# A change to a kernel

A Trainium2 kernel in raw Bass. Each change is traced through the code before it is run; then its result is given, and at the end why.

## The inputs

From the reference program:

~~~python
kernel_name = 'mk_decoder_postln_d2_seqx_r8_53abc7'
~~~

The reference program's inputs, by name, type and shape:

~~~text
x: float32 [32, 64, 256]
ctx_2048: float32 [32, 64, 256]
L0_attn_Wq: float32 [256, 256]
L0_attn_Wk: float32 [256, 256]
L0_attn_Wv: float32 [256, 256]
L0_attn_Wo: float32 [256, 256]
L0_attn_gamma: float32 [16]
L0_attn_beta: float32 [16]
L0_xattn_q_w: float32 [256, 256]
L0_xattn_q_b: float32 [256]
L0_xattn_k_w: float32 [256, 256]
L0_xattn_k_b: float32 [256]
L0_xattn_v_w: float32 [256, 256]
L0_xattn_v_b: float32 [256]
L0_xattn_k_img_w: float32 [256, 256]
L0_xattn_k_img_b: float32 [256]
L0_xattn_v_img_w: float32 [256, 256]
L0_xattn_v_img_b: float32 [256]
L0_xattn_o_w: float32 [256, 256]
L0_xattn_o_b: float32 [256]
L0_xattn_norm_q_w: float32 [256]
L0_xattn_norm_k_w: float32 [256]
L0_xattn_norm_k_img_w: float32 [256]
L0_ffn_Wg: float32 [16, 256]
L0_ffn_W1: float32 [16, 176, 256]
L0_ffn_W3: float32 [16, 176, 256]
L0_ffn_W2: float32 [16, 256, 176]
L0_ffn_Ws1: float32 [352, 256]
L0_ffn_Ws3: float32 [352, 256]
L0_ffn_Ws2: float32 [256, 352]
L1_attn_Wq: float32 [256, 256]
L1_attn_Wk: float32 [256, 64]
L1_attn_Wv: float32 [256, 64]
L1_attn_Wo: float32 [256, 256]
L1_xattn_Wq: float32 [256, 256]
L1_xattn_Wk: float32 [256, 256]
L1_xattn_Wv: float32 [256, 256]
L1_ffn_rw1: float32 [256, 128]
L1_ffn_rw2: float32 [128, 8]
L1_ffn_w1: float32 [8, 256, 1024]
L1_ffn_b1: float32 [8, 1024]
L1_ffn_w2: float32 [8, 1024, 256]
L1_ffn_b2: float32 [8, 256]
~~~

## The kernel

This version passes the check below. Parts that the changes do not touch are left out, as marked.

~~~python
import concourse.bass as bass
from concourse import mybir
from contextlib import ExitStack
import numpy as np
F32 = mybir.dt.float32
U32 = mybir.dt.uint32
ACT = mybir.ActivationFunctionType
ALU = mybir.AluOpType
AX = mybir.AxisListType.X
BATCH, SEQ, DIM = 32, 64, 256
TOKENS = BATCH * SEQ
P = 128
TILES = TOKENS // P
# ... lines 14 to 16 left out
KC = DIM // P
# ... lines 18 to 22 left out
E1, I1, TOP1 = 8, 1024, 2
# ... lines 24 to 27 left out
class Event:
# ... lines 29 to 35 left out
    def prime(self, engine):
        engine.sem_inc(self.sem, self.per * self.step)
# ... lines 38 to 41 left out
        self.sem, self.per, self.k = es.enter_context(nc.semaphore(name)), per, 0
# ... lines 43 to 49 left out
    def __init__(self, sem, k=0):
        self.sem, self.k = sem, k
# ... lines 52 to 57 left out
class Ring:
# ... lines 59 to 78 left out
    def skip(self, engine, count, g, first, end):
        a, b = self.at[first] if first else 0, self.at[end] if end else len(self.uses)
        before, n = (sum(count is self.full or self.emptied[e] is count for _, e in part)
                     for part in (self.uses[:a], self.uses[a:b]))
# ... lines 83 to 86 left out
        engine.sem_inc(count.sem, n)
# ... lines 88 to 99 left out
def settle(engine, passed):
    engine.sem_inc(passed, 1)
# ... lines 102 to 104 left out
    last = max(lag for _, lag in stages)
# ... lines 106 to 135 left out
def core_pe(nc, pe, g, c, ring, still, masked, S, OB, weights, turned, values, O, OT, ident, out_product,
            fill=None):
    hc = c.h // KC
    for step in range(TG + c.lag + 2):
        if step < TG:
            t = step
            for b in range(c.nb):
# ... lines 143 to 151 left out
                m, lo = divmod(8 * b, hc)
# ... lines 153 to 212 left out
        to = O[:, t % 2, :].rearrange("p (s j d) -> p j s d", s=2, d=c.d)
    else:
        to = O[:, t % 2, :].rearrange("p (j s d) -> p j s d", s=2, d=c.d)
# ... lines 216 to 229 left out
def mask_bank(nc, act, dst, src, hm, c, b, which):
    m, lo = divmod(8 * b, c.h // KC)
    for h in which:
        to, x, mask = dst[:, m, :, lo + h, :], src[:, m, :].rearrange("p (s q) -> p s q", s=GSEQ), hm[:, lo + h:lo + h + 1]
# ... lines 234 to 246 left out
    def __init__(self, es, nc, fx, x, continues=None):
        self.fx = fx
# ... lines 249 to 259 left out
    def root(self, nc, pool, g, t, mv, rs, neghalf, chain, of=0):
# ... lines 261 to 281 left out
def softmax_act(nc, act, g, c, ring, S, W, WT, OT, scale, empty=None):
    for step in range(TG + c.lag + 1):
        if step < TG:
            for b in range(2):
                act.wait_ge(c.s_used.sem, c.s_used.at(g, 2 * step + b))
                part = W[:, step % 2, 8 * b:8 * b + 8, :]
                nc.scalar.activation(part, part, ACT.Exp, scale=scale).then_inc(c.p_ready.sem, 1)
# ... lines 289 to 305 left out
        last = nc.tensor.transpose(ring.bank(name)[:, m * P:(m + 1) * P], src, ident[:])
# ... lines 307 to 310 left out
        last = nc.tensor.matmul(dst, stills[i], movings[i], start=i == 0, stop=i == n - 1)
# ... lines 312 to 314 left out
def layer0(nc, es, io, fx):
    PJ, SB, OB = fx.PJ, fx.SB, fx.OB
# ... lines 317 to 319 left out
    fx.linear_core, fx.softmax_core = la, xa
# ... lines 321 to 329 left out
    ahead = [((n, t), e) for n, e in (("la_qk", "D"), ("xa_k", "D"), ("la_v", "A")) for t in range(TG)]
# ... lines 331 to 353 left out
    fx.norms = (ln1, ln2)
# ... lines 355 to 357 left out
    with ExitStack() as mem:
        def sb(name, shape):
            return mem.enter_context(nc.sbuf_tensor("l0_" + name, shape, F32))
# ... lines 361 to 374 left out
        W, WT = sb("W", [P, 2, H16, SEQ]), sb("WT", [P, 2, H16 // 2, P])
# ... lines 376 to 389 left out
        with nc.Block() as block:
            @block.sync
            def _(sp):
# ... lines 393 to 418 left out
                for dst, done, n in ((fx.xs[SHARED * TOKENS:, :], fx.slots_zeroed, fx.NS0),
                                     (fx.xs1[TOKENS:, :], fx.slots_zeroed1, fx.NS1)):
                    sp.dma_start(dst.rearrange("(n p) d -> p n d", p=P),
                                 fx.zeros[:].unsqueeze(1).broadcast_to([P, n, DIM])).then_inc(done, 16)
            @block.gpsimd
            def _(pool):
# ... lines 425 to 427 left out
                for a in range(2):
                    half = slice(a * SEQ, (a + 1) * SEQ)
# ... lines 430 to 456 left out
            def _(act):
# ... lines 458 to 460 left out
                def inputs(g):
# ... lines 462 to 467 left out
                    for t in range(TG):
                        name = ("la_v", t)
                        ring.wait_full(act, g - 1, name)
                        for s in range(PER):
                            half = slice(s * SEQ, (s + 1) * SEQ)
# ... lines 473 to 479 left out
                def group(g):
# ... lines 481 to 484 left out
                    for step in range(TG + la.lag + 2):
                        if step < TG:
                            for b in range(la.nb):
                                act.wait_ge(la.s_used.sem, la.s_used.at(g, step * la.nb + b))
                                part = W[:, step % 2, 8 * b:8 * b + 8, :]
                                nc.scalar.activation(part, part, ACT.Square, scale=0.25).then_inc(la.p_ready.sem, 1)
# ... lines 491 to 532 left out
            def _(dve):
# ... lines 534 to 547 left out
                def inputs(g, chain, at):
                    for t in range(TG):
                        name = ("la_qk", t)
                        ring.wait_full(dve, g - 1, name)
                        nc.vector.tensor_tensor(QB[:, t, :].rearrange("p (n o) -> p n o", o=P),
                                                ring.bank(name)[:].rearrange("p (n o) -> p n o", o=P),
                                                cb[:].unsqueeze(1).broadcast_to([P, 4, P]),
                                                ALU.add).then_inc(emptied["D"].sem, 1)
# ... lines 556 to 559 left out
                    for t in range(TG):
                        name = ("xa_k", t)
                        ring.wait_full(dve, g - 1, name)
                        nc.vector.tensor_tensor(QB2[:, t, DIM:2 * DIM], ring.bank(name)[:, 0:DIM], kb[:],
                                                ALU.add).then_inc(emptied["D"].sem, 1)
# ... lines 565 to 573 left out
                def group(g):
                    def residual(name, t, old, norm):
                        ring.wait_full(dve, g, (name, t))
                        nc.vector.tensor_tensor(X[:, t, :], ring.bank((name, t))[:, 0:DIM], old,
                                                ALU.add).then_inc(emptied["D"].sem, 1)
# ... lines 579 to 582 left out
                    for step in range(TG + la.lag + 3):
# ... lines 584 to 590 left out
                        for name, t in la.fillers.get(step, []):
                            bank = ring.bank((name, t))
                            if name == "xa_v":
                                ring.wait_full(dve, g, (name, t))
                                for a in range(2):
                                    half = slice(a * SEQ, (a + 1) * SEQ)
# ... lines 597 to 617 left out
                    for n, t in xq_steps:
                        if n == "xa_q":
                            ring.wait_full(dve, g, (n, t))
                            nc.vector.tensor_tensor(QB2[:, t, 0:DIM], ring.bank((n, t))[:, 0:DIM], qb[:],
                                                    ALU.add).then_inc(emptied["D"].sem, 1)
# ... lines 623 to 772 left out
class Route:
    def __init__(self, es, nc, mem, kept, x, e, k, groups, slot_tiles, first_tile,
# ... lines 775 to 777 left out
        sb = lambda n, shape, dt=F32: mem.enter_context(nc.sbuf_tensor(x + n, shape, dt))
# ... lines 779 to 795 left out
        self.texp = sb("texp", [P, first_tile + slot_tiles], I32)
        sem = lambda n: es.enter_context(nc.semaphore(x + n))
        self.shifted, self.exped = sem("shifted"), sem("exped")
        self.counted = sem("counted")
        self.placed = sem("placed")
# ... lines 801 to 818 left out
    def on_dve(self, nc, dve, logits, tri, last_first, thresholds, tile_row, rank_bank, total_bank):
# ... lines 820 to 897 left out
        v.tensor_copy(self.texp[:, self.first_tile:], self.texpf[:]).then_inc(self.placed, 1)
PEEL = 8
def tile_pipeline(engine, step, n, split=0, at_split=None):
# ... lines 901 to 910 left out
def follows(ahead, k):
    return ahead is None or ahead >= k
def moe0(nc, es, io, fx):
# ... lines 914 to 916 left out
    with ExitStack() as mem:
        def sb(name, shape, dt=F32):
            return mem.enter_context(nc.sbuf_tensor("m0_" + name, shape, dt))
        def sem(name):
            return es.enter_context(nc.semaphore("m0_" + name))
# ... lines 922 to 924 left out
        XG, XGT = sb("XG", [P, 4, DIM]), sb("XGT", [P, 2, KC * P])
        SG, H, HT = sb("SG", [P, 2, I0]), sb("H", [P, 2, I0]), sb("HT", [P, 2, 2, P])
# ... lines 927 to 929 left out
        BT, BH, BU, BY = fx.PJ, fx.SB[0:2], fx.SB[2:4], fx.OB
# ... lines 931 to 934 left out
        u_full, gate, h_done = sem("u_full"), sem("gate"), sem("h_done")
        ht_full, ht_used = sem("ht_full"), sem("ht_used")
        y_full, y_used = sem("y_full"), sem("y_used")
        stored = [sem(f"stored{b}") for b in range(2)]
        with nc.Block() as block:
            @block.sync
            def _(sp):
                for b in range(2):
                    sp.sem_inc(stored[b], 16)
                def load(j, b):
                    sp.wait_ge(t_full, j + 1)
                    sp.dma_start(XG[:, b, :], fx.xs[bass.ds(j * P, P), :]).then_inc(ld_x[b], 16)
# ... lines 947 to 950 left out
                sp.dma_start(W2A[:, E0:EALL, :], io["w2"][0:P, E0:EALL, :]).then_inc(ld_sh, 16)
                sp.dma_start(W2B[0:KI, E0:EALL, :], io["w2"][P:I0, E0:EALL, :]).then_inc(ld_sh, 16)
# ... lines 953 to 955 left out
                sp.dma_start(W2A[:, 0:E0, :], io["w2"][0:P, 0:E0, :]).then_inc(ld_w, 16)
                sp.dma_start(W2B[0:KI, 0:E0, :], io["w2"][P:I0, 0:E0, :]).then_inc(ld_w, 16)
                for j in range(4, 7):
                    load(j, j % 4)
                def step(j, b, ahead):
# ... lines 961 to 963 left out
                    sp.dma_start(fx.ys[bass.ds(j * P, P), :], Y[:, b % 2, :]).then_inc(stored[b % 2], 16)
# ... lines 965 to 968 left out
            def _(pool):
                pool.wait_ge(ld_xd, 16)
                pool.wait_ge(fx.slots_zeroed, 16)
                pool.wait_ge(r.placed, 1)
# ... lines 973 to 978 left out
            def _(act):
                r.on_act(nc, act)
                def rows(j, b):
                    act.wait_ge(t_full, j + 5)
                    nc.scalar.activation(XGT[:, b % 2, :], BT[b % 2][:, 0:KC * P], ACT.Copy).then_inc(t_used, 1)
                def silu(j, b):
                    act.wait_ge(u_full, j + 1)
                    nc.scalar.activation(SG[:, b % 2, :], BU[b % 2][:, 0:I0], ACT.Silu).then_inc(gate, 1)
                def turned_product(j, b):
                    act.wait_ge(ht_full, j + 1)
                    nc.scalar.activation(HT[:, b % 2, 0, :], BH[b % 2][:, 0:P], ACT.Copy)
                    nc.scalar.activation(HT[0:KI, b % 2, 1, :], BH[b % 2][0:KI, P:2 * P], ACT.Copy).then_inc(ht_used, 1)
# ... lines 991 to 1005 left out
            def _(dve):
# ... lines 1007 to 1009 left out
                r.on_dve(nc, dve, fx.LG[:], fx.tri[:], fx.last_first[:, 0:E0], fx.thresholds[:], fx.tile_row[:], BH[0], BH[1])
                def product(j, b):
                    dve.wait_ge(gate, j + 1)
                    nc.vector.tensor_tensor(H[:, b % 2, :], BU[b % 2][:, I0:IW], SG[:, b % 2, :],
                                            ALU.mult).then_inc(h_done, 1)
                def step(j, b, ahead):
                    if follows(ahead, 2):
# ... lines 1017 to 1024 left out
            def _(pe):
                pe.sem_inc(t_full, 4)
                r.on_pe(nc, pe, fx.before, fx.ones, BH[0], BH[1])
                def expert(j):
                    return pe.value_load(r.texp[0:1, bass.ds(j, 1)], min_val=0, max_val=EALL - 1)
                def rows(j, b):
                    pe.wait_ge(ld_x[b], 4 * (j - b) + 16)
                    for m in range(KC):
                        last = nc.tensor.transpose(BT[b % 2][:, m * P:(m + 1) * P], XG[:, b, m * P:(m + 1) * P],
                                                   fx.ident[:])
                    last.then_inc(t_full, 1)
                def gate_up(j, b):
                    e = expert(j)
                    pe.wait_ge(t_used, j + 1)
                    for m in range(KC):
                        last = nc.tensor.matmul(BU[b % 2][:, 0:IW], XGT[:, b % 2, m * P:(m + 1) * P],
                                                W13[:, m, bass.ds(e, 1), :], start=m == 0, stop=m == KC - 1)
                    last.then_inc(u_full, 1)
                def turn_product(j, b):
                    pe.wait_ge(h_done, j + 1)
                    nc.tensor.transpose(BH[b % 2][:, 0:P], H[:, b % 2, 0:P], fx.ident[:])
                    nc.tensor.transpose(BH[b % 2][0:KI, P:2 * P], H[:, b % 2, P:I0], fx.ident[:]).then_inc(ht_full, 1)
                def step(j, b, ahead):
                    if follows(ahead, 3):
                        rows(j + 3, (b + 3) % 4)
                    if follows(ahead, 2):
                        gate_up(j + 2, b + 2)
                    if follows(ahead, 1):
                        turn_product(j + 1, b + 1)
                    e = expert(j)
                    if not follows(ahead, 2):
                        pe.wait_ge(y_used, j - 1)
                    pe.wait_ge(ht_used, j + 1)
                    nc.tensor.matmul(BY[b % 2][:, 0:DIM], HT[:, b % 2, 0, :], W2A[:, bass.ds(e, 1), :],
                                     start=True, stop=False)
                    nc.tensor.matmul(BY[b % 2][:, 0:DIM], HT[0:KI, b % 2, 1, :], W2B[0:KI, bass.ds(e, 1), :],
                                     start=False, stop=True).then_inc(y_full, 1)
                def routed():
                    pe.wait_ge(r.placed, 1)
# ... lines 1064 to 1073 left out
def layer1(nc, es, io, fx):
    PJ, SB, OB = fx.PJ, fx.SB, fx.OB
# ... lines 1076 to 1107 left out
    with ExitStack() as mem:
        def sb(name, shape, dt=F32):
            return mem.enter_context(nc.sbuf_tensor("l1_" + name, shape, dt))
        wq, wk, wv, wo = sb("wq", [P, KC, DIM]), sb("wk", [P, KC, DIM]), sb("wv", [P, KC, SEQ]), sb("wo", [P, KC, DIM])
        xwq, xwkv = sb("xwq", [P, KC, DIM]), sb("xwkv", [P, KC, 2 * DIM])
        rw1, rw2 = sb("rw1", [P, KC, P]), sb("rw2", [P, E1])
# ... lines 1114 to 1122 left out
        W, WT = sb("W", [P, 2, H32, SEQ]), sb("WT", [P, 2, H16 // 2, P])
        VS, VX = sb("VS", [P, TG, PER, 8, 2 * 17]), sb("VX", [P, TG, H32, 2 * 9])
        O, OT, HR = sb("O", [P, 2, DIM]), sb("OT", [P, KC, GTOK]), sb("HR", [P, GTOK])
        SS, R = sb("SS", [P, 2, TG, H32]), sb("R", [P, 2, TG, H32])
# ... lines 1127 to 1132 left out
        with nc.Block() as block:
            @block.sync
            def _(sp):
# ... lines 1136 to 1139 left out
                with sp.Fori(0, GROUPS) as g:
                    ring.wait_filled_before(sp, g, ("xb_v", TG - 1))
                    sp.dma_start(CT[:], io["cT"][:, bass.ds(g * GTOK, GTOK)].rearrange(
                        "(m p) t -> p m t", p=P)).then_inc(ld_c.sem, 16)
                    sp.wait_ge(combined.sem, combined.at(g, -1))
                    for dst, src, first in ((XIN[:], fx.xs, 0), (SH[:, 0], fx.ys, 0), (SH[:, 1], fx.ys, TOKENS)):
                        sp.dma_start(dst, src[bass.ds(g * GTOK + first, GTOK), :].rearrange(
                            "(t p) d -> p t d", p=P)).then_inc(ld_r.sem, 16)
            @block.gpsimd
            def _(pool):
                def gather(g):
                    pool.wait_ge(combined.sem, combined.at(g, -1))
                    nc.gpsimd.tensor_copy(slots[:], fx.pos0[:, bass.ds(g * TG, TG), :]).then_inc(slots_read.sem, 1)
                    pool.wait_ge(slots_read.sem, slots_read.at(g, 0))
                    settle(pool, fx.pool_passed)
                    for t in range(TG):
                        for k in range(TOP0):
                            pool.indirect_dma_start(
                                out=GA[:, t, k, :], out_offset=None, in_=fx.ys,
                                in_offset=bass.IndirectOffsetOnAxis(ap=slots[:, t, k:k + 1], axis=0),
# ... lines 1160 to 1167 left out
                for a in range(2):
                    half = slice(a * SEQ, (a + 1) * SEQ)
                    nc.gpsimd.memset(VS[half, :, :, :, a * 17 + 16:a * 17 + 17].rearrange(
                        "p t s j o -> p (t s) j o"), 1.0)
                    last = nc.gpsimd.memset(VX[half, :, :, a * 9 + 8:a * 9 + 9], 1.0)
# ... lines 1173 to 1189 left out
            def _(act):
# ... lines 1191 to 1193 left out
                with act.Fori(0, GROUPS) as g:
# ... lines 1195 to 1199 left out
                    def empty(name, t):
# ... lines 1201 to 1203 left out
                        for s in range(PER):
                            half = slice(s * SEQ, (s + 1) * SEQ)
                            last = nc.scalar.activation(VX[half, t, :, s * 9:s * 9 + 8],
                                                        heads(ring.bank((name, t))[half, 0:DIM], H32), ACT.Copy)
# ... lines 1208 to 1216 left out
                    for t in range(TG):
                        name = ("sa_v", t)
                        ring.wait_full(act, g, name)
                        for a in range(2):
                            half = slice(a * SEQ, (a + 1) * SEQ)
                            last = nc.scalar.activation(
                                VS[half, t, :, :, a * 17:a * 17 + 16].rearrange("p s (v i) d -> p (s v) i d", i=2),
                                ring.bank(name)[half, 0:PER * SEQ].rearrange("p (v d) -> p v d", d=16).unsqueeze(
                                    2).broadcast_to([SEQ, PER * 4, 2, 16]), ACT.Copy)
# ... lines 1226 to 1252 left out
                    act.dma_start(fx.xs1[bass.ds(g * GTOK, GTOK), :].rearrange(
                        "(t p) d -> p t d", p=P), X[:]).then_inc(kept_x.sem, 16)
                    ring.wait_full(act, g, ("r1_h", 0))
                    nc.scalar.activation(HR[:], ring.bank(("r1_h", 0))[:], ACT.Gelu).then_inc(emptied["A"].sem, 1)
                act.wait_ge(kept_x.sem, 16 * (GROUPS + 1))
            @block.vector
            def _(dve):
                emptied["D"].prime(dve)
                combined.prime(dve)
                def combine(g, chain, at):
                    chain.link(dve, at, nc.vector.tensor_scalar(weight[:], fx.wt0[:, bass.ds(g * TG, TG), :],
                                                                1.0, None, ALU.mult))
                    dve.wait_ge(ld_r.sem, ld_r.at(g, 0))
                    chain.link(dve, at, nc.vector.tensor_tensor(XN[:], XIN[:], SH[:, 0], ALU.add))
                    chain.link(dve, at, nc.vector.tensor_tensor(XN[:], XN[:], SH[:, 1], ALU.add))
                    dve.wait_ge(gathered.sem, gathered.at(g, TG - 1))
                    for k in range(TOP0):
                        for t in range(TG):
                            last = nc.vector.scalar_tensor_tensor(out=XN[:, t, :], in0=GA[:, t, k, :],
                                                                  scalar=weight[:, t, k:k + 1], in1=XN[:, t, :],
                                                                  op0=ALU.mult, op1=ALU.add)
# ... lines 1274 to 1279 left out
                def group(g, more):
                    def residual(name, t, norm, order):
# ... lines 1282 to 1285 left out
                        nc.vector.tensor_tensor(x, y, x, ALU.add).then_inc(emptied["D"].sem, 1)
                        ring.wait_emptied(dve, g, (name, t))
                        norm.moments(nc, dve, g, t, X[:, t, :], st, mv, dve_chain)
                    def head_sums(n, name, squares):
                        for t in range(TG):
                            ring.wait_emptied(dve, g, (name, t))
                            last = nc.vector.tensor_reduce(SS[:, n, t, :], heads(squares[:, t, :], H32), AX, ALU.add)
# ... lines 1293 to 1314 left out
                    for n, values, done in ((0, QN, qn), (1, KN, kn)):
                        for t in range(TG):
                            nc.vector.tensor_tensor(heads(values[:, t, :], H32), heads(values[:, t, :], H32),
                                                    R[:, n, t, :].unsqueeze(2).broadcast_to([P, H32, D32]),
# ... lines 1319 to 1332 left out
                    nc.vector.tensor_scalar(fx.LG1[:, bass.ds(g * TG, TG), :],
                                            ring.bank(name)[:, 0:TG * E1].rearrange("p (t e) -> p t e", e=E1),
# ... lines 1335 to 1342 left out
            def _(pe):
                full.prime(pe)
                pe.wait_ge(ld_n, NLOADS + 16)
                with pe.Fori(0, GROUPS) as g:
# ... lines 1347 to 1349 left out
                    def turn_rows(name, t, done, src):
                        ring.before_fill(pe, g, (name, t))
                        pe.wait_ge(done.sem, done.at(g, t))
                        turn(nc, pe, g, ring, (name, t), [src[:, t, m * P:(m + 1) * P] for m in range(KC)], fx.ident)
# ... lines 1354 to 1369 left out
                    def context(name, t):
                        if (name, t) == ("xb_k", 0):
                            pe.wait_ge(ld_c.sem, ld_c.at(g, 0))
                        lo = DIM if name == "xb_v" else 0
                        fill(name, t, chunks(CT, t), [xwkv[:, m, lo:lo + DIM] for m in range(KC)], DIM)
                    def out_sa(bank, t):
                        return product(nc, bank[:, 0:DIM], chunks(OT, t), [wo[:, m, :] for m in range(KC)])
                    core_pe(nc, pe, g, sa, ring, QKT[:, 0:KC], KM, SB, OB, WS, WT, VS, O, OT, fx.ident, out_sa,
# ... lines 1378 to 1388 left out
                    def out_xb(bank, t):
                        for a in range(2):
                            last = nc.tensor.transpose(bank[:, a * P:(a + 1) * P], OT[:, a, t * P:(t + 1) * P],
                                                       fx.ident[:])
                        return last
                    core_pe(nc, pe, g, xb, ring, KT, QM, SB, OB, W, None, VX, O, OT, fx.ident, out_xb)
# ... lines 1395 to 1397 left out
                    fill("r1_h", 0, [rw1[:, m, :] for m in range(KC)], [XT[:, m, :] for m in range(KC)], GTOK)
                    name = ("r1_logit", 0)
                    ring.before_fill(pe, g, name)
                    ring.wait_emptied(pe, g, ("r1_h", 0))
                    for t in range(TG):
                        last = nc.tensor.matmul(ring.bank(name)[:, t * E1:(t + 1) * E1], HR[:, t * P:(t + 1) * P],
                                                rw2[:], start=True, stop=True)
                    last.then_inc(full.sem, 1)
# ... lines 1406 to 1412 stand in the diff
        def sem(name):
            return es.enter_context(nc.semaphore("m1_" + name))
        AC, ZB = keep("AC", [P, TILES, E2]), keep("ZB", [P, DIM])
        z_done = sem("z_done")
        with ExitStack() as mem:
# ... lines 1418 to 1429 stand in the diff
                at[0] += n
# ... lines 1431 to 1452 stand in the diff
                @block.sync
                def _(sp):
                    for b in range(2):
                        sp.sem_inc(stored[b], 16)
                    for dst, src in ((b1T, io["b1T"]), (eye, io["eye"])):
# ... lines 1458 to 1483 stand in the diff
                    for b in range(2):
                        sp.wait_ge(stored[b], 16 + 8 * NS)
                @block.gpsimd
                def _(pool):
                    pool.wait_ge(ld_xd, 16)
                    pool.wait_ge(fx.slots_zeroed1, 16)
                    pool.wait_ge(r.placed, 1)
                    for t in range(TILES):
                        for k in range(TOP1):
# ... lines 1493 to 1518 stand in the diff
                    dve.wait_ge(ld_s, 48)
# ... lines 1520 to 1526 stand in the diff
                    do(dve, nc.vector.tensor_reduce(
                        used[:], BU[1][:, 0:TOP1 * TILES * E1].rearrange("p (k t e) -> p k e t", k=TOP1, t=TILES), AX,
                        ALU.max))
                    do(dve, nc.vector.tensor_scalar(used[:], used[:], 0.0, None, ALU.is_gt))
                    for k in range(TOP1):
                        weight = r.wt[:, :, k].unsqueeze(2).broadcast_to([P, TILES, E1])
                        for lo, x, op in ((0, used[:, k].unsqueeze(1).broadcast_to([P, TILES, E1]), ALU.add),
                                          (E1, r.hot[:, k], ALU.subtract)):
                            out = AC[:, :, lo:lo + E1]
                            if k == 0 and op == ALU.add:
                                do(dve, nc.vector.tensor_tensor(out, x, weight, ALU.mult))
                                continue
                            do(dve, nc.vector.tensor_tensor(term[:], x, weight, ALU.mult))
                            if k == 0:
                                do(dve, nc.vector.tensor_scalar(out, term[:], -1.0, None, ALU.mult))
                            else:
                                do(dve, nc.vector.tensor_tensor(out, out, term[:], op))
                    def expert(j):
                        return dve.value_load(r.texp[0:1, bass.ds(j, 1)], min_val=0, max_val=E1 - 1)
# ... lines 1546 to 1555 stand in the diff
                        dve.wait_ge(y_full, j + 1)
                        dve.wait_ge(stored[b % 2], 8 * (j + (2 - b % 2)))
                        nc.vector.tensor_copy(Y[:, b % 2, :], BY[b % 2][:, 0:DIM]).then_inc(y_used, 1)
                    dve.wait_ge(z_full, 1)
                    nc.vector.tensor_tensor(ZB[0:E2, :], BY[1][0:E2, 0:DIM], b2[0:E2, :], ALU.add).then_inc(z_done, 1)
                    bias(0, 0)
                    tile_pipeline(dve, step, NS)
# ... lines 1563 to 1568 stand in the diff
                    pe.wait_ge(z_parts, 1)
                    for e in range(E1):
                        pe.wait_ge(ld_w2[e], 16)
                        for c in range(CH):
                            last = nc.tensor.matmul(BY[1][0:E2, 0:DIM], GB[:, e, c, :], w2[:, e, c, :],
                                                    start=e == 0 and c == 0, stop=e == E1 - 1 and c == CH - 1)
                    last.then_inc(z_full, 1)
                    pe.wait_ge(z_done, 1)
                    pe.wait_ge(r.placed, 1)
                    def expert(j):
                        return pe.value_load(r.texp[0:1, bass.ds(j, 1)], min_val=0, max_val=E1 - 1)
                    def rows(j, b):
                        pe.wait_ge(ld_x[b], 4 * (j - b) + 16)
                        for m in range(KC):
                            last = nc.tensor.transpose(BT[b % 2][:, m * P:(m + 1) * P],
# ... lines 1584 to 1612 stand in the diff
                        last.then_inc(y_full, 1)
                    rows(0, 0)
                    rows(1, 1)
                    up(0, 0)
                    tile_pipeline(pe, step, NS)
        PAIRS, AHEAD = TILES // 2, 4
        gathered = [sem(f"gathered{i}") for i in range(AHEAD)]
        ld_xd = sem("ld_x_again")
        ac_full, ac_used = sem("ac_full"), sem("ac_used")
# ... lines 1622 to 1627 left out
        with ExitStack() as mem:
            def sb(name, shape):
                return mem.enter_context(nc.sbuf_tensor("fin_" + name, shape, F32))
# ... lines 1631 to 1635 left out
            with nc.Block() as block:
                @block.gpsimd
                def _(pool):
                    for p in range(PAIRS):
                        if p >= AHEAD:
                            pool.wait_ge(gathered[p % AHEAD], 32 * TOP1 * (p // AHEAD))
                        for t in range(2 * p, 2 * p + 2):
                            for k in range(TOP1):
                                pool.indirect_dma_start(
                                    out=GA[:, t, k, :], out_offset=None, in_=fx.ys1,
                                    in_offset=bass.IndirectOffsetOnAxis(ap=fx.pos1[:, t, k:k + 1], axis=0),
# ... lines 1647 to 1656 left out
                def _(act):
                    for g in range(GROUPS):
                        act.wait_ge(ac_full, g + 1)
                        nc.scalar.activation(ACT_T[0:E2, g, :], turned_banks[g][0:E2, :], ACT.Copy).then_inc(ac_used, 1)
# ... lines 1661 to 1665 left out
                def _(dve):
# ... lines 1667 to 1674 left out
                    for p in range(PAIRS):
                        dve.wait_ge(rest_full, p // 2 + 1)
                        do(dve, nc.vector.tensor_tensor(X[:, pair(p)], banks[p][:].rearrange("p (t d) -> p t d", t=2),
                                                        X[:, pair(p)], ALU.add))
                        dve.wait_ge(gathered[p % AHEAD], 32 * TOP1 * (p // AHEAD + 1))
                        for k in range(TOP1):
                            for t in range(2 * p, 2 * p + 2):
                                last = nc.vector.scalar_tensor_tensor(
                                    out=X[:, t, :], in0=GA[:, t, k, :], scalar=fx.wt1[:, t, k:k + 1], in1=X[:, t, :],
                                    op0=ALU.mult, op1=ALU.add)
# ... lines 1685 to 1695 left out
                def _(pe):
                    for g in range(GROUPS):
                        for t in range(TG):
                            last = nc.tensor.transpose(turned_banks[g][0:E2, t * P:(t + 1) * P],
                                                       AC[:, g * TG + t, :], fx.ident[:])
                        last.then_inc(ac_full, 1)
                    for g in range(GROUPS):
                        pe.wait_ge(ac_used, max(g + 1, min(2 * g - 1, GROUPS)))
                        for t in range(TG):
                            last = nc.tensor.matmul(banks[2 * g + t // 2][:, t % 2 * DIM:(t % 2 + 1) * DIM],
                                                    ACT_T[0:E2, g, t * P:(t + 1) * P], ZB[0:E2, :], start=True, stop=True)
# ... lines 1707 to 1709 left out
def decoder(nc, io):
    es = ExitStack()
    with es:
        fx = Fixed()
        def sb(name, shape):
            return es.enter_context(nc.sbuf_tensor(name, shape, F32))
        banks = [es.enter_context(nc.psum_tensor(f"bank{i}", [P, 512], F32)) for i in range(8)]
        fx.PJ, fx.SB, fx.OB = banks[0:2], banks[2:6], banks[6:8]
        fx.ident, fx.ones = sb("ident", [P, P]), sb("ones", [P, P])
        fx.cmask = sb("cmask", [P, SEQ])
        fx.cneg = sb("cneg", [P, SEQ])
        fx.hm16 = sb("hm16", [P, 8])
        fx.hm8 = sb("hm8", [P, 16])
        fx.neghalf, fx.epsln, fx.epsrms = sb("neghalf", [P, 1]), sb("epsln", [P, 1]), sb("epsrms", [P, 1])
        fx.NS0 = -(-((TOKENS * TOP0 + E0 * (P - 1)) // P) // 4) * 4
        fx.NS1 = -(-((TOKENS * TOP1 + E1 * (P - 1)) // P) // 4) * 4
        rows = SHARED * TOKENS + fx.NS0 * P
        fx.xs, fx.ys = (nc.dram_tensor(n, (rows, DIM), F32).ap() for n in ("xs", "ys"))
        fx.xs1, fx.ys1 = (nc.dram_tensor(n, (rows, DIM), F32).ap() for n, rows in
                          (("xs1", TOKENS + fx.NS1 * P), ("ys1", fx.NS1 * P)))
        fx.tri = sb("tri", [P, NGRP, NGRP])
        fx.last_first = sb("last_first", [P, E0])
        fx.before = sb("before", [P, P])
        fx.thresholds = sb("thresholds", [P, TILES])
        fx.tile_row = sb("tile_row", [P, fx.NS0])
        fx.zeros = sb("zeros", [P, DIM])
        fx.slots_zeroed = es.enter_context(nc.semaphore("slots_zeroed"))
        fx.slots_zeroed1 = es.enter_context(nc.semaphore("slots_zeroed1"))
        fx.LG, fx.LG1 = sb("LG", [P, TILES, E0]), sb("LG1", [P, TILES, E1])
        (fx.pos0, fx.wt0), (fx.pos1, fx.wt1) = (
            (es.enter_context(nc.sbuf_tensor(n + "pos", [P, TILES, k], U32)), sb(n + "wt", [P, TILES, k]))
            for n, k in (("r0_", TOP0), ("r1_", TOP1)))
        fx.ready = es.enter_context(nc.semaphore("constants"))
        fx.READY = 15 * 16
        fx.dve_passed, fx.pool_passed = (es.enter_context(nc.semaphore(n)) for n in ("dve_passed", "pool_passed"))
        with nc.Block() as block:
            @block.scalar
            def _(act):
                for dst, src in ((fx.ident, io["ident"]), (fx.ones, io["ones"]), (fx.cmask, io["cmask"]), (fx.cneg, io["cneg"]),
# ... lines 1749 to 1757 left out
def layouts(a):
    f = np.float32
    ar = {}
    x, c = a["x"].reshape(TOKENS, DIM), a["ctx_2048"].reshape(TOKENS, DIM)
    ar["x"], ar["xT"], ar["cT"] = x, x.T, c.T
    ar["la_wq"], ar["la_wk"], ar["la_wv"] = a["L0_attn_Wq"], a["L0_attn_Wk"], a["L0_attn_Wv"].T
    ar["la_wo"] = a["L0_attn_Wo"].T.reshape(8, 2, 16, DIM).transpose(1, 0, 2, 3).reshape(DIM, DIM)
    ar["gb"] = np.stack([np.tile(a["L0_attn_gamma"], 8), np.tile(a["L0_attn_beta"], 8)], 1)
    ar["xa_wq"], ar["xa_wk"], ar["xa_wo"] = a["L0_xattn_q_w"].T, a["L0_xattn_k_img_w"].T, a["L0_xattn_o_w"].T
    ar["xa_wv"] = a["L0_xattn_v_img_w"].T.reshape(DIM, 8, 2, 16).transpose(0, 2, 1, 3).reshape(DIM, DIM)
    vb = a["L0_xattn_v_img_b"].reshape(8, 2, 16).transpose(1, 0, 2).reshape(2, 1, P)
    ar["vb"] = np.tile(vb, (1, SEQ, 1)).reshape(P, P)
    for n, k in (("qb", "q_b"), ("kb", "k_img_b"), ("ob", "o_b"), ("nq", "norm_q_w"), ("nk", "norm_k_img_w")):
        ar[n] = np.tile(a["L0_xattn_" + k][None, :], (P, 1))
    ar["wg"] = a["L0_ffn_Wg"].T
    p, q = np.arange(P)[:, None], np.arange(SEQ)[None, :]
    ar["ident"], ar["ones"] = np.eye(P, dtype=f), np.ones((P, P), f)
    ar["cmask"] = (p % SEQ <= q).astype(f)
    ar["cneg"] = np.where(q <= p % SEQ, f(0), f(NEG)).astype(f)
    ar["hm16"] = (p // 16 == np.arange(8)).astype(f)
    ar["hm8"] = (p // 8 == np.arange(16)).astype(f)
    ar["neghalf"], ar["epsln"], ar["epsrms"] = (np.full((P, 1), v, f) for v in (-0.5, EPS_LN, EPS_RMS))
    e = np.arange(NGRP)
    ar["last_first"] = np.tile(np.arange(E0, 0, -1, dtype=f), (P, 1))
    ar["tri"] = np.tile((e[None, :] < e[:, None]).astype(f), (P, 1, 1))
    t = np.arange(P)
    ar["before"] = (t[:, None] < t[None, :]).astype(f)
    ar["thresholds"] = np.tile(np.arange(TILES, dtype=f) * P, (P, 1))
    ar["tile_row"] = np.tile(np.arange(-(-((TOKENS * TOP0 + E0 * (P - 1)) // P) // 4) * 4, dtype=f), (P, 1))
    ar["zeros"] = np.zeros((P, DIM), f)
    ar["sa_wq"], ar["sa_wv"], ar["sa_wo"] = a["L1_attn_Wq"], a["L1_attn_Wv"], a["L1_attn_Wo"]
    ar["sa_wk"] = np.repeat(a["L1_attn_Wk"].reshape(DIM, 4, 1, 16), 4, 2).reshape(DIM, DIM)
    kv = np.concatenate([a["L1_xattn_Wk"], a["L1_xattn_Wv"]])
    ar["xb_wq"], ar["xb_wkv"] = a["L1_xattn_Wq"].T, np.concatenate([kv[0::2], kv[1::2]]).T
    ar["rw1"], ar["rw2"] = a["L1_ffn_rw1"], a["L1_ffn_rw2"]
    both = [np.concatenate([a["L0_ffn_" + n], a["L0_ffn_" + m].reshape(SHARED, I0, DIM)]) for n, m in
            (("W1", "Ws1"), ("W3", "Ws3"))]
    w13 = np.concatenate(both, 1)
# ... lines 1796 to 1804 stand in the diff
    ar["centre"] = (np.eye(P) - (p // 16 == np.arange(P) // 16) / 16).astype(f)
    return {k: np.ascontiguousarray(v) for k, v in ar.items()}
def kernel(**inputs):
    import concourse.bacc as _bacc
    from concourse.bass_utils import run_bass_kernel_spmd as _run
    arrays = layouts({k: np.asarray(v) for k, v in inputs.items()})
    nc = _bacc.Bacc("TRN2", target_bir_lowering=False, num_devices=1)
    io = {}
    for name, v in arrays.items():
        io[name] = nc.dram_tensor("in_" + name, v.shape, mybir.dt.from_np(v.dtype), kind="ExternalInput").ap()
# ... lines 1815 to 1817 left out
    return r.results[0]["out"].reshape(BATCH, SEQ, DIM)
~~~

## The check

Each version is built for the chip and then run in the instruction-level simulator with its race detector on. The run must end, and the outputs must be finite and agree with the reference within bounds. A version can fail by a data race, a semaphore race, a deadlock, NaN or inf, wrong values, a read of memory that it has not written, or a refusal by the build. The simulator fills memory that was never written with NaN and refuses most reads of bytes that still belong to an earlier tile.

## Change 1, to the kernel above

~~~diff
--- before.py
+++ after.py
@@ -1406,7 +1406,7 @@
 def moe1(nc, es, io, fx):
     NS, CH = fx.NS1, I1 // P
     E2 = 2 * E1
-    HALF, HC = I1 // 2, CH // 2
+    HC, WB = CH // 2, 4
     with ExitStack() as kept:
         def keep(name, shape):
             return kept.enter_context(nc.sbuf_tensor("m1_" + name, shape, F32))
@@ -1418,12 +1418,12 @@
             def sb(name, shape):
                 return mem.enter_context(nc.sbuf_tensor("m1_" + name, shape, F32))
             r = Route(es, nc, mem, (fx.pos1, fx.wt1), "r1_", E1, TOP1, 0, NS, 0, TOKENS)
-            w1, w2 = sb("w1", [P, KC, E1, I1]), sb("w2", [P, E1, CH, DIM])
-            b1 = sb("b1", [P, E1, I1])
+            w1, w2 = sb("w1", [P, WB, KC, I1]), sb("w2", [P, E1, CH, DIM])
             b1T, b2 = sb("b1T", [P, E1, CH]), sb("b2", [P, DIM])
+            g1T = sb("g1T", [P, E1, CH])
             eye = sb("eye", [P, E1, E2])
             GB = sb("GB", [P, E1, CH, E2])
-            work = sb("work", [P, 4 * DIM + 2 * KC * P + I1 + 2 * I1 + 2 * DIM])
+            work = sb("work", [P, 4 * DIM + 2 * KC * P + 2 * I1 + 2 * DIM])
             XD = work[:, 0:TILES * DIM].rearrange("p (t d) -> p t d", t=TILES)
             at = [0]
             def part(n):
@@ -1431,22 +1431,19 @@
                 return work[:, at[0] - n:at[0]]
             XG = part(4 * DIM).rearrange("p (b d) -> p b d", b=4)
             XGT = part(2 * KC * P).rearrange("p (b d) -> p b d", b=2)
-            H = part(I1)
             HT = part(2 * I1).rearrange("p (b c q) -> p b c q", b=2, c=CH)
             Y = part(2 * DIM).rearrange("p (b d) -> p b d", b=2)
             used, term = sb("used", [P, TOP1, E1]), sb("term", [P, TILES, E1])
             BT, BU, BH, BY = fx.PJ, fx.SB[0:2], fx.SB[2:4], fx.OB
             ld_s, ld_xd = sem("ld_s"), sem("ld_xd")
-            ld_w1 = [sem(f"ld_w1_{i}") for i in range(E1 // 2)]
+            ld_w1 = [sem(f"ld_w1_{b}") for b in range(WB)]
             ld_w2 = [sem(f"ld_w2_{e}") for e in range(E1)]
-            w1_in = sem("w1_in")
             sent = sem("sent")
             ld_x = [sem(f"ld_x{b}") for b in range(4)]
             z_gelu, z_parts, z_full = sem("z_gelu"), sem("z_parts"), sem("z_full")
             used_full = sem("used_full")
             t_full, t_used = sem("t_full"), sem("t_used")
-            u_full, h_done = sem("u_full"), sem("h_done")
-            ht_full, ht_used = sem("ht_full"), sem("ht_used")
+            u_full, h_done, h_gelu = sem("u_full"), sem("h_done"), sem("h_gelu")
             y_full, y_used = sem("y_full"), sem("y_used")
             stored = [sem(f"stored{b}") for b in range(2)]
             with nc.Block() as block:
@@ -1458,26 +1455,27 @@
                         sp.dma_start(dst[:], src).then_inc(ld_s, 16)
                     sp.dma_start(b2[0:E2, :], io["b2"]).then_inc(ld_s, 16)
                     sp.dma_start(XD, fx.xs1[0:TOKENS, :].rearrange("(t p) d -> p t d", p=P)).then_inc(ld_xd, 16)
-                    def load_w1(e):
-                        sp.dma_start(w1[:, :, e, :], io["m1_w1"][:, :, e, :]).then_inc(ld_w1[e // 2], 16)
-                        sp.dma_start(b1[:, e, :], io["b1"][:, e, :]).then_inc(ld_w1[e // 2], 16)
-                    load_w1(0)
-                    load_w1(1)
                     for e in range(E1):
                         sp.dma_start(w2[:, e], io["m1_w2"][:, e]).then_inc(ld_w2[e], 16)
                     sp.wait_ge(sent, 16 * TILES * TOP1)
                     def load(j, b):
                         sp.wait_ge(t_full, j + 1)
                         sp.dma_start(XG[:, b, :], fx.xs1[bass.ds(TOKENS + j * P, P), :]).then_inc(ld_x[b], 16)
+                    def load_w1(j, b):
+                        e = sp.value_load(r.texp[0:1, bass.ds(j, 1)], min_val=0, max_val=E1 - 1)
+                        sp.wait_ge(u_full, 2 * j + 2)
+                        sp.dma_start(w1[:, b].rearrange("p m i -> p (m i)"), io["m1_w1"][bass.ds(e * P, P), :]).then_inc(ld_w1[b], 16)
+                    sp.wait_ge(r.placed, 1)
                     for j in range(4):
                         load(j, j)
-                    for e in range(2, E1):
-                        load_w1(e)
+                        load_w1(j, j)
                     for j in range(4, 6):
                         load(j, j % 4)
                     def step(j, b, ahead):
                         if follows(ahead, 6):
                             load(j + 6, (b + 2) % 4)
+                        if follows(ahead, 4):
+                            load_w1(j + 4, b)
                         sp.wait_ge(y_used, j + 1)
                         sp.dma_start(fx.ys1[bass.ds(j * P, P), :], Y[:, b % 2, :]).then_inc(stored[b % 2], 16)
                     tile_pipeline(sp, step, NS)
@@ -1493,26 +1491,27 @@
                             pool.indirect_dma_start(
                                 out=fx.xs1, out_offset=bass.IndirectOffsetOnAxis(ap=r.row[:, t, k:k + 1], axis=0),
                                 in_=XD[:, t, :], in_offset=None).then_inc(sent, 16)
-                    for i in range(E1 // 2):
-                        pool.wait_ge(ld_w1[i], 64)
-                        pool.sem_inc(w1_in, 2)
                 @block.scalar
                 def _(act):
                     r.on_act(nc, act)
                     act.wait_ge(ld_s, 48)
-                    nc.scalar.activation(b1T[:], b1T[:], ACT.Gelu).then_inc(z_gelu, 1)
+                    nc.scalar.activation(g1T[:], b1T[:], ACT.Gelu).then_inc(z_gelu, 1)
                     def rows(j, b):
                         act.wait_ge(t_full, j + 5)
                         nc.scalar.activation(XGT[:, b % 2, :], BT[b % 2][:, 0:KC * P], ACT.Copy).then_inc(t_used, 1)
+                    def gelu(j, b):
+                        for i in range(2):
+                            act.wait_ge(h_done, 2 * j + i + 3)
+                            half = HT[:, b % 2, i * HC:(i + 1) * HC, :].rearrange("p c q -> p (c q)")
+                            nc.scalar.activation(half, half, ACT.Gelu).then_inc(h_gelu, 1)
                     def step(j, b, ahead):
                         if follows(ahead, 2):
                             rows(j + 2, b)
-                        for i in range(2):
-                            act.wait_ge(ht_full, 2 * j + i + 1)
-                            nc.scalar.activation(HT[:, b % 2, i * HC:(i + 1) * HC, :].rearrange("p c q -> p (c q)"),
-                                                 BH[i][:], ACT.Gelu).then_inc(ht_used, 1)
+                        if follows(ahead, 1):
+                            gelu(j + 1, b + 1)
                     rows(0, 0)
                     rows(1, 1)
+                    gelu(0, 0)
                     tile_pipeline(act, step, NS)
                 @block.vector
                 def _(dve):
@@ -1520,7 +1519,7 @@
                     r.on_dve(nc, dve, fx.LG1[:], fx.tri[:], fx.last_first[:, 0:E1], fx.thresholds[:], fx.tile_row[:], BH[0], BH[1])
                     do = r.steps
                     dve.wait_ge(z_gelu, 1)
-                    nc.vector.tensor_tensor(GB[:], b1T[:].unsqueeze(3).broadcast_to([P, E1, CH, E2]),
+                    nc.vector.tensor_tensor(GB[:], g1T[:].unsqueeze(3).broadcast_to([P, E1, CH, E2]),
                                             eye[:].unsqueeze(2).broadcast_to([P, E1, CH, E2]),
                                             ALU.mult).then_inc(z_parts, 1)
                     dve.wait_ge(used_full, 1)
@@ -1546,10 +1545,12 @@
                     def bias(j, b):
                         e = expert(j)
                         for i in range(2):
-                            dve.wait_ge(u_full, 2 * j + i + 1)
-                            nc.vector.tensor_tensor(H[:, i * HALF:(i + 1) * HALF].unsqueeze(1), BU[i][:].unsqueeze(1),
-                                                    b1[:, bass.ds(e, 1), i * HALF:(i + 1) * HALF],
-                                                    ALU.add).then_inc(h_done, 1)
+                            dve.wait_ge(u_full, 2 * (j + WB) + i + 1)
+                            nc.vector.tensor_tensor(
+                                HT[:, b % 2, i * HC:(i + 1) * HC, :].unsqueeze(1),
+                                BU[i][:].rearrange("p (o c q) -> p o c q", o=1, c=HC),
+                                b1T[:, bass.ds(e, 1), i * HC:(i + 1) * HC].unsqueeze(3).broadcast_to([P, 1, HC, P]),
+                                ALU.add).then_inc(h_done, 1)
                     def step(j, b, ahead):
                         if follows(ahead, 1):
                             bias(j + 1, b + 1)
@@ -1563,6 +1564,8 @@
                 @block.tensor
                 def _(pe):
                     pe.sem_inc(t_full, 4)
+                    pe.sem_inc(h_done, 2)
+                    pe.sem_inc(u_full, 2 * WB)
                     r.on_pe(nc, pe, fx.before, fx.ones, BH[0], BH[1])
                     nc.tensor.matmul(BU[1][:, 0:TOP1 * TILES * E1], fx.ones[:], r.hot[:].rearrange("p k t e -> p (k t e)"),
                                      start=True, stop=True).then_inc(used_full, 1)
@@ -1584,29 +1587,26 @@
                                                        XG[:, b, m * P:(m + 1) * P], fx.ident[:])
                         last.then_inc(t_full, 1)
                     def up(j, b):
-                        e = expert(j)
                         pe.wait_ge(t_used, j + 1)
-                        pe.wait_ge(w1_in, e + 1)
+                        pe.wait_ge(ld_w1[b], 4 * (j - b) + 16)
                         for i in range(2):
-                            for m in range(KC):
-                                last = nc.tensor.matmul(BU[i][:], XGT[:, b % 2, m * P:(m + 1) * P],
-                                                        w1[:, m, bass.ds(e, 1), i * HALF:(i + 1) * HALF],
-                                                        start=m == 0, stop=m == KC - 1)
+                            pe.wait_ge(h_done, 2 * j + i + 1)
+                            for c in range(HC):
+                                lo = (i * HC + c) * P
+                                for m in range(KC):
+                                    last = nc.tensor.matmul(BU[i][:, c * P:(c + 1) * P],
+                                                            w1[:, b, m, lo:lo + P],
+                                                            XGT[:, b % 2, m * P:(m + 1) * P],
+                                                            start=m == 0, stop=m == KC - 1)
                             last.then_inc(u_full, 1)
                     def step(j, b, ahead):
                         if follows(ahead, 2):
                             rows(j + 2, (b + 2) % 4)
-                        for i in range(2):
-                            pe.wait_ge(h_done, 2 * j + i + 1)
-                            for c in range(HC):
-                                lo = (i * HC + c) * P
-                                last = nc.tensor.transpose(BH[i][:, c * P:(c + 1) * P], H[:, lo:lo + P], fx.ident[:])
-                            last.then_inc(ht_full, 1)
                         if follows(ahead, 1):
-                            up(j + 1, b + 1)
+                            up(j + 1, (b + 1) % 4)
                         e = expert(j)
                         for i in range(2):
-                            pe.wait_ge(ht_used, 2 * j + i + 1)
+                            pe.wait_ge(h_gelu, 2 * j + i + 1)
                             for c in range(i * HC, (i + 1) * HC):
                                 last = nc.tensor.matmul(BY[b % 2][:, 0:DIM], HT[:, b % 2, c, :],
                                                         w2[:, bass.ds(e, 1), c, :], start=c == 0, stop=c == CH - 1)
@@ -1796,9 +1796,8 @@
     ar["w13"] = w13.transpose(2, 0, 1).reshape(KC, P, EALL, 2 * I0)
     w2 = np.concatenate([a["L0_ffn_W2"], a["L0_ffn_Ws2"].reshape(DIM, SHARED, I0).transpose(1, 0, 2)])
     ar["w2"] = w2.transpose(2, 0, 1)
-    ar["m1_w1"] = a["L1_ffn_w1"].reshape(E1, KC, P, I1).transpose(2, 1, 0, 3)
+    ar["m1_w1"] = a["L1_ffn_w1"].reshape(E1, KC, P, I1).transpose(0, 2, 1, 3).reshape(E1 * P, KC * I1)
     ar["m1_w2"] = a["L1_ffn_w2"].reshape(E1, I1 // P, P, DIM).transpose(2, 0, 1, 3)
-    ar["b1"] = np.tile(a["L1_ffn_b1"][None], (P, 1, 1))
     ar["b1T"] = a["L1_ffn_b1"].reshape(E1, I1 // P, P).transpose(2, 0, 1)
     ar["b2"] = np.concatenate([a["L1_ffn_b2"], np.zeros((E1, DIM), f)])
     ar["eye"] = np.tile(np.concatenate([np.eye(E1, dtype=f)] * 2, 1), (P, 1, 1))
~~~

### Trace

1. The hunks in order.
   - Constants: `HALF` goes and `WB = 4` arrives.
   - Buffers: `w1` becomes `[P, WB, KC, I1]`, `b1` goes, `g1T` is new, and `work` loses `I1` columns.
   - `H` goes, so `HT` and `Y` move down inside `work`.
   - Semaphores: `ld_w1` is one per slot. `w1_in`, `ht_full` and `ht_used` go, and `h_gelu` is new.
   - Sync: `load_w1` picks an expert by register and fills slot `b`.
   - Pool: the `w1_in` loop goes.
   - Scalar: GELU of the bias goes to `g1T`, and `gelu` works in place on `HT`.
   - Vector: `GB` reads `g1T`, and `bias` writes `HT` from `BU`.
   - Tensor: `h_done` and `u_full` are primed, `up` produces hidden units on partitions, and the transposes into `BH` go.
   - Layout: `m1_w1` becomes rows of expert and partition, and `b1` goes.

2. Space and aliasing. `w1` goes from 64 KiB to 32 KiB per partition, `b1` (32 KiB) and 4 KiB of `work` go, and `g1T` adds 256 bytes, so use falls. `work` is now 1024 + 512 + 2048 + 512 = 4096 columns. `XD` takes `TILES * DIM` = 4096, an exact fit. `XG` is 0..1023, `XGT` 1024..1535, `HT` 1536..3583, `Y` 3584..4095. All of `Y` now lies under `XD`. Can `Y` be written while the scatters still read `XD`? Sync waits `sent, 16 * TILES * TOP1` before `load(0, 0)`. The first `Y` copy needs `y_full`, hence `HT`, `up`, `t_used`, `t_full`, `ld_x`, and so that wait. The chain closes it.

3. Mathematics. The array is `lhsT.T @ rhs`. With `w1[:, b, m, lo:lo + P]` stationary and `XGT[:, ..., m]` moving, `BU[i][:, c*P:(c+1)*P]` holds hidden unit `(i*HC + c)*128 + p` on partition p and tokens on columns. The removed transposes gave `HT` that same form. DRAM row e*128 + p, column m*1024 + i, matches `transpose(0, 2, 1, 3)` and the `"p m i -> p (m i)"` destination. Row bounds: 7*128 + 128 = 1024 rows. The bias `b1T[p, e, c]` is `b1[e, c*128 + p]`, constant over tokens, so the stride-zero axis is right. The GELU that overwrote `b1T` now writes `g1T`, and `GB` follows it. `b1T` therefore stays raw, and Vector waits `ld_s, 48` (three loads) before it.

4. PSUM groups. Four slices share bank `BU[i]`, each with `start=m == 0`. Does a later start damage an earlier slice? The Trainium skill's PSUM page says `first_mm` clears written-bits over the bank and leaves data alone. Each slice finishes its two matmuls before the next opens, so nothing accumulates onto cleared bits. Output is 512 fp32, one bank.

5. `u_full`, primed to 8 by `pe.sem_inc(u_full, 2 * WB)`. Sync for j = 0..3 needs 2, 4, 6, 8, all met. For j = 4 it needs 10, reached when both halves of `up(0)` have finished, and slot 0 was read by just that. In `step(j)`, `load_w1(j + 4, b)` needs 2j + 10 = 8 + 2(j + 1). At j = 35 the last load, 39, needs 80, meaning `up(35)` is done. `follows(ahead, 4)` stops later ones. Vector's `bias(0)` needs 9 and 10, so the prime alone cannot pass it.

6. `ld_w1[b]`: one DMA of 16 per use, and `up(j, b)` waits `4 * (j - b) + 16`. j = 0 gives 16, j = 4 gives 32, j = 39 with b = 3 gives 160 = 10 uses. The call is `up(j + 1, (b + 1) % 4)`, so b = 3 wraps to slot 0 at a multiple of four. Only one load per slot is in flight, so partial engine counts cannot mix. Could `load_w1(j + 4, b)` receive b above 3? The pipeline body at lines 901 to 910 is left out. `NS1` is rounded up to a multiple of 4 (40 here), which suits b in 0..3, and the unseen line is not counted as a fault.

7. `h_done`, primed to 2 by the tensor queue. `up(0)` needs 1 and 2, met by the prime. `up(1)` needs 3 and 4, which are `bias(0)`, the reader of the `BU` banks. `gelu(j)` half i needs 2j + i + 3 = the prime plus that half of `bias(j)`. At j = 39 it needs 81 and 82, and 2 + 80 = 82. Can a Vector increment precede the prime? Vector first waits `u_full` 9, which comes from a matmul issued after the prime. The two increments are ordered.

8. First use of the banks. `BU[1]` holds the `used_full` product, read by a Vector reduce. `up(0)` comes after `pe.wait_ge(z_done, 1)`, and `z_done` is raised later on the Vector queue than the reduce, a queue the skill calls strict FIFO, with `do` between. `BY[1]` is covered by the same wait. `BH` is used only in routing now.

9. `HT` reuse. `bias(j + 1)` overwrites slot (j + 1) % 2, last read by the down product of tile j - 1. Vector's `step(j - 1)` waited `y_full, j` before that, which is the end of that product. Scalar's in-place GELU of tile j - 1 preceded it through `h_gelu`. The down product waits `h_gelu, 2 * j + i + 1`, raised by the half it reads.

10. `BY` reuse now that `ht_used` is gone. The down product of j writes the bank that the copy of j - 2 reads. `h_gelu` for j follows `bias(j)`, which sits in Vector's `step(j - 1)`, after that copy in `step(j - 2)`. Ordered, also in the final trip where no `up` follows.

11. `XGT` reuse. `rows(j + 2)` on Scalar waits `t_full` j + 7, from transposes issued after `up(j)` in the tensor queue. Matmuls complete in program order, so `up(j)` has read the slot.

12. Deadlock. Tensor `step(j)`: `up(j + 1)` needs `bias(j)` (Vector step j - 1, before its `y_full` wait), `t_used` j + 2 (Scalar step j - 1, before `gelu(j)`), and a weight load from Sync step j - 3. The down product needs `gelu(j)`, Scalar step j - 1, whose `rows(j + 1)` needs the transposes of tensor step j - 1. Every need points backwards. At the start, Sync waits `r.placed`, which does not depend on its later loads, and the `w2` loads needed for `z_full` precede that wait.

13. New operands. Sync's `value_load` reads `texp` after `placed`. Indices reach at most 39 of 40 columns. The `bias` operands have a unit axis, 4 and 128, three free axes like `GB`, with one PSUM input. Scalar works SBUF to SBUF. DMA touches no PSUM.

14. No fault is found. The riskiest new access is the refill of a `w1` slot while the array may still read it, closed by `sp.wait_ge(u_full, 2 * j + 2)`. Residual doubt lies in the hidden pipeline's range of `b` and in the builder's handling of Sync's register load. The forecast is a pass.

Verdict before the run: it passes the check (chance of passing: 85 in 100).

### Result

The version passed the check.

## Why change 1 passed

A near version failed with a data race:

~~~text
RaceCondition: Single-core race (core 0)
READ(m1_w1) without proper synchronization with prior op WRITE(m1_w1) that updates m1_ld_w1_0 to 32, but this READ only waited on m1_ld_w1_0 >= 16. The prior op is SDMA packets on HWDGE queue of SP (qSPDynamicHW) engines 0,1,2,3,4,5,6,7,8,9,10,11,12,13,14,15 (#311 on engine 0).
Prior Instruction I-6938 :  SP DMACopy out=[dt.float32@m1_w1_set:[[8192, 128], [1, 2048]], R64[SP_bcreg0_lo:SP_bcreg0_hi]] in=[dt.float32@in_m1_w1_set:R[SP_tmp_6936][[2048, 128], [1, 2048]], R64[SP_bcreg0_lo:SP_bcreg0_hi]] queue=qSPDynamicHW mode=Copy oob_is_err=True cce_op=AluOpType.bypass single_packet=False ant_dge_precooked=True  update:S[m1_ld_w1_0]+=16
[cut]
~~~

From that version to this one:

~~~diff
--- before.py
+++ after.py
@@ -1589,5 +1589,5 @@
                     def up(j, b):
                         pe.wait_ge(t_used, j + 1)
-                        pe.wait_ge(ld_w1[b % WB], 4 * (j - b) + 16)
+                        pe.wait_ge(ld_w1[b], 4 * (j - b) + 16)
                         for i in range(2):
                             pe.wait_ge(h_done, 2 * j + i + 1)
@@ -1596,5 +1596,5 @@
                                 for m in range(KC):
                                     last = nc.tensor.matmul(BU[i][:, c * P:(c + 1) * P],
-                                                            w1[:, b % WB, m, lo:lo + P],
+                                                            w1[:, b, m, lo:lo + P],
                                                             XGT[:, b % 2, m * P:(m + 1) * P],
                                                             start=m == 0, stop=m == KC - 1)
@@ -1604,5 +1604,5 @@
                             rows(j + 2, (b + 2) % 4)
                         if follows(ahead, 1):
-                            up(j + 1, b + 1)
+                            up(j + 1, (b + 1) % 4)
                         e = expert(j)
                         for i in range(2):
~~~

The weakest place is the wrap of the four-slot weight ring. `load_w1(j + 4, b)` refills slot `b` and adds 16 to `ld_w1[b]`, so tile j needs its slot's semaphore at 16 per use. `pe.wait_ge(ld_w1[b], 4 * (j - b) + 16)` gives that only if `b` is the slot, 0 to 3, with j - b a multiple of four. The call `up(j + 1, (b + 1) % 4)` ensures it: from step j = 3, b = 3 it makes `up(4, 0)`, which waits for 32.

The near version called `up(j + 1, b + 1)`. There step 3 makes `up(4, 4)`. `b % WB` picks semaphore 0, but the threshold still uses the unwrapped b: 4 * (4 - 4) + 16 = 16, met already by the first load. The message says exactly this: the read of `m1_w1` "only waited on m1_ld_w1_0 >= 16", while the prior SP DMA brings it to 32. The tile number is inferred from these values; the message does not print it.

The opposite hazard, refilling a slot still being read, is closed by `sp.wait_ge(u_full, 2 * j + 2)`.

The deciding rule is the code's count, together with the Trainium skill's DMA page: data has landed only at the full increment of 16.

The trace in hindsight. The forecast was right. Step 6 decided it: "j = 4 gives 32" and "b = 3 wraps to slot 0 at a multiple of four" are the very count that the near version missed. Recounted, NS1 is 40, the last tile on slot 3 waits for 160, and the last load, tile 39, waits for `u_full` 80.



Step 6 rests on the left-out body of `tile_pipeline` for the range of b, and step 8 on the left-out steps behind `do`. The pass settles step 14's two doubts for the build and the simulator: b stays within the four slots, and Sync's `value_load` was accepted. Behaviour on a chip: not run.

To carry over. When a buffer ring's slot index also enters a wait's threshold, as in `4 * (j - b) + 16`, check the wrapping trip: taking the modulus only where the buffer and semaphore are indexed leaves the threshold one use short.
